# A change to a kernel

A Trainium2 kernel in raw Bass. Each change is traced through the code before it is run; then its result is given, and at the end why.

## The inputs

From the reference program:

~~~python
kernel_name = 'mk_adaln_d1_jaxref_r4_7e2388'
~~~

The reference program's inputs, by name, type and shape:

~~~text
L0_attn_query: float32 [4, 2048, 256]
L0_attn_Wq: float32 [256, 256]
L0_attn_Wk: float32 [256, 256]
L0_attn_Wv: float32 [256, 256]
L0_attn_Wo: float32 [256, 256]
L0_attn_lambda_q1: float32 [8]
L0_attn_lambda_k1: float32 [8]
L0_attn_lambda_q2: float32 [8]
L0_attn_lambda_k2: float32 [8]
L0_attn_subln_w: float32 [16]
L0_ffn_weight: float32 [256, 256]
L0_c: float32 [4, 256]
L0_wmod: float32 [256, 1536]
~~~

## The kernel

This version passes the check below. Parts that the changes do not touch are left out, as marked.

~~~python
from contextlib import ExitStack
import numpy as np
import concourse.bass as bass
from concourse import mybir
ALU = mybir.AluOpType
ACT = mybir.ActivationFunctionType
AX = mybir.AxisListType
F32 = mybir.dt.float32
BF16 = mybir.dt.bfloat16
P = 128
POLY = [0.7355579137802124, 2.0393989086151123, 2.827145576477051, 2.613037347793579, 1.8219317197799683]
LEAD = 1.3595123291015625
# ... lines 13 to 16 left out
ONE_PAIR = float(np.array([0x3F803F80], np.uint32).view(np.float32)[0])
# ... lines 18 to 20 left out
class Chain:
    def __init__(self, eng, sem, start, passed=None):
        self.eng, self.sem, self.start, self.count, self.passed = eng, sem, start, 0, passed
    def then(self, instruction):
        self.count += 1
        instruction.then_inc(self.sem, 1)
        self.eng.wait_ge(self.sem, self.start + self.count)
        if self.passed:
            self.eng.sem_inc(self.passed, 1)
def adaln_diff_attention(nc, x, wqT, wkT, wvT, woT, lq1, lk1, lq2, lk2, subln, wfT, cT, wmod, out):
    B, T, E = x.shape
    HD = lq1.shape[0]
    VD = 2 * HD
    NH = E // VD
    NS = 2 * NH
    NG = NS // 4
    CH = 512
    NC = T // CH
    NB = T // P
    BPC = CH // P
    EC = E // P
    PAIRS = 2
# ... lines 43 to 45 left out
    VW = 32
    PARTS = 3
    UNITS = NC * NB
    BODY = 2 * UNITS
    SEGS = 2 * NC
    GP = NG // 2
    assert GP == NC
    QK_ROWS = [(0, 0), (0, 1), (0, 2), (1, 0), (1, 1), (2, 0)]
# ... lines 54 to 60 stand in the diff
    MAX_SIZE = 256.0
    LAMBDA_INIT = float(0.8 - 0.6 * np.exp(-0.3 * 12))
    SCALING = float(np.float32(HD ** -0.5))
    EPS = 1e-5
    A_STEPS, E_STEPS = 8, 6
    PIECES = 4
# ... lines 67 to 72 stand in the diff
    def close(first):
        return [first + p for p in range(PIECES)]
# ... lines 75 to 84 left out
    def steps_of(body):
        b, gp = body // GP, body % GP
        turn = gp == GP - 1 and b < B - 1
        at = {}
# ... lines 89 to 120 left out
    def shares_below(n):
        if n <= 0:
            return 0
        k, at = divmod(n, PAIRS * NB)
# ... lines 125 to 128 left out
    RING_AT = {u: r for r, u in enumerate(RING)}
# ... lines 130 to 138 left out
    TAIL_E = [(NC - 2, i) for i in range(len(E_LAST[-1]), E_STEPS)] + [(NC - 1, i) for i in range(E_STEPS)]
    LAST_JOB = (B - 1) * NC
# ... lines 141 to 151 stand in the diff
    DMA = 16
    q_scr = nc.dram_tensor("q_scr", [B, E, ROWS, T], BF16, kind="Internal").ap()
    k_scr = nc.dram_tensor("k_scr", [B, E, ROWS, T], BF16, kind="Internal").ap()
    v_scr = nc.dram_tensor("v_scr", [B, NG, P, NB, 2 * VW], F32, kind="Internal").ap()
    m_scr = nc.dram_tensor("m_scr", [B, NS, PARTS, T], BF16, kind="Internal").ap()
    attn_scr = nc.dram_tensor("attn_scr", [B, E, T], F32, kind="Internal").ap()
    mod_scr = nc.dram_tensor("mod_scr", [B, 2, E], F32, kind="Internal").ap()
    with ExitStack() as ctx:
        def sb(name, shape, dt=F32):
            return ctx.enter_context(nc.sbuf_tensor(name, shape, dt))
        def sem(name):
            return ctx.enter_context(nc.semaphore(name))
# ... lines 164 to 168 left out
        wmod_sb = sb("wmod_sb", [P, EC, 6 * E])
# ... lines 170 to 186 left out
        keys = [sb(f"keys{i}", [P, PAIRS, T], BF16) for i in range(2)]
        queries = [sb(f"queries{i}", [P, PAIRS, T], BF16) for i in range(2)]
        values = [sb(f"values{i}", [P, NB, 2, VW]) for i in range(2)]
        probs = sb("probs", [P, PRING, PAIRS, 2, CH])
# ... lines 191 to 206 left out
        a_x = sb("a_x", [P, BPC, E])
        stats = sb("stats", [P, BPC, 6])
        moments = sb("moments", [P, BPC, 2])
        a_ve = sb("a_ve", [P, BPC])
        a_rstd = sb("a_rstd", [P, BPC])
        normed = sb("normed", [P, BPC, E])
        a_hT = sb("a_hT", [P, EC, CH])
        a_qk = sb("a_qk", [P, 4, CH])
# ... lines 215 to 220 left out
        a_v = sb("a_v", [P, NG, BPC, 2, VW])
        e_attn = sb("e_attn", [P, EC, CH])
        e_x = sb("e_x", [P, BPC, E])
# ... lines 224 to 228 left out
        e_rstd = sb("e_rstd", [P, BPC])
        e_hT = sb("e_hT", [P, EC, CH])
        e_y = sb("e_y", [P, BPC, E])
# ... lines 232 to 239 left out
        m_cols = sb("m_cols", [P, NB, NS])
        m_split = sb("m_split", [P, NB, NS, PARTS], BF16)
# ... lines 242 to 247 stand in the diff
        slots = [ps[:, 2 * s:2 * s + 2, :] for s in range(SLOTS)]
        pv = ps[:, 6, :]
        def slot_of(body, n):
            return (body * 2 * BODY + n) % SLOTS
        def place_of(body, s):
            return (s % 2, s // 2) if body == LAST else (s // NC, s % NC)
        def probs_of(unit):
            return d_probs if shared_unit(unit) else probs[:, RING_AT[unit] % PRING, :, :, :]
        aux = ps[:, 7, :]
        sp_passed, pool_passed, pe_passed, dve_passed = (sem(f"{e}_passed") for e in ("sp", "pool", "pe", "dve"))
        consts_set = sem("consts_set")
        c_loaded = sem("c_loaded")
        wmod_rest_loaded = sem("wmod_rest_loaded")
# ... lines 261 to 265 left out
        late_product = sem("late_product")
        p_turned = sem("p_turned")
        p_turned_read = sem("p_turned_read")
        p_projected = sem("p_projected")
        p_projected_read = sem("p_projected_read")
        p_bounded = sem("p_bounded")
        p_valued = sem("p_valued")
        p_valued_read = sem("p_valued_read")
        p_head = sem("p_head")
        p_rest_done = sem("p_rest_done")
        p_middle = sem("p_middle")
# ... lines 277 to 282 stand in the diff
        start_chain = sem("start_chain")
        silu_done = sem("silu_done")
# ... lines 285 to 290 left out
        a_loaded = sem("a_loaded")
        a_var = sem("a_var")
        a_rstd_done = sem("a_rstd_done")
        a_normed = sem("a_normed")
# ... lines 295 to 297 left out
        a_split = sem("a_split")
        a_pool_chain = sem("a_pool_chain")
        a_chain = sem("a_chain")
# ... lines 301 to 326 left out
        group_loaded = [sem(f"group_loaded{i}") for i in range(2)]
        scores_ready = sem("scores_ready")
        exp_done = sem("exp_done")
# ... lines 330 to 340 left out
        block = ctx.enter_context(nc.Block())
        @block.sync
# ... lines 343 to 348 stand in the diff
                    part = QK_ROWS[first]
                    if i < 2:
# ... lines 351 to 353 left out
                    sp.dma_start((q_scr, k_scr)[i // 2][bass.ds(b, 1), c * P:(c + 1) * P, first:first + n, bass.ds(tc * CH, CH)].rearrange("o p r t -> p (o r) t"),
                                 src).then_inc(stored, DMA)
            def store_v(b, tc, stored):
                sp.dma_start(v_scr[bass.ds(b, 1), :, :, bass.ds(tc * BPC, BPC), :].rearrange("o g p n w -> p (o g) (n w)"),
                             a_v[:, :, :, :, :].rearrange("p g n h w -> p g (n h w)")).then_inc(stored, DMA)
            def a_store_qk(job, b, tc, i):
                sp.wait_ge(a_split, (job + 1) * 4 + i + 1)
# ... lines 361 to 366 left out
            def e_loads(b, tc):
                for c in range(EC):
                    sp.dma_start(e_attn[:, c, :], attn_scr[bass.ds(b, 1), c * P:(c + 1) * P, bass.ds(tc * CH, CH)].rearrange("o p t -> p (o t)")).then_inc(e_loaded, DMA)
                sp.dma_start(e_x[:, :, :], x[bass.ds(b, 1), bass.ds(tc * CH, CH), :].rearrange("o (n p) e -> p (o n) e", p=P)).then_inc(e_loaded, DMA)
            def e_modulation(b):
                for i in range(2):
                    sp.dma_start(e_gate[:, i, :], mod_scr[bass.ds(b, 1), i, :].broadcast_to([P, E])).then_inc(e_mod_loaded, DMA)
# ... lines 374 to 376 left out
            def rows_of(b, g, buf, loaded, t=slice(0, T)):
                for half in range(2):
                    for tile, scr in ((queries[buf], q_scr), (keys[buf], k_scr)):
                        src = scr[bass.ds(b, 1), bass.ds(g * 4 * HD + half * 2 * HD, 2 * HD), :, t]
                        sp.dma_start(tile[64 * half:64 * half + KQ, :, t], src.rearrange("o (s d) r t -> (d r) (o s) t", d=HD)).then_inc(loaded, DMA)
# ... lines 382 to 390 stand in the diff
                sp.dma_start(values[buf][:, :, :, :].rearrange("p n h w -> p n (h w)"),
                             src.rearrange("o u p n w -> p (o u n) w")).then_inc(group_loaded[buf], DMA)
            def maxima_rows(b, g, buf, loaded):
                for half in range(2):
                    at = 64 * half + KQ
                    src = m_scr[bass.ds(b, 1), bass.ds(g * 4 + half * 2, 2), :, :]
# ... lines 397 to 440 stand in the diff
            sp.wait_ge(m_stored, NC * DMA)
            exact_runs = sp.alloc_register("sp_exact_runs")
            sp.reg_mov(exact_runs, 0)
            for b in range(B):
                sp.wait_ge(m_flag_set, b + 1)
# ... lines 446 to 452 stand in the diff
                    rows_of(b, 0, 0, m_rows_loaded)
# ... lines 454 to 459 left out
                for gp in range(GP):
                    body = b * GP + gp
                    turn = gp == GP - 1 and b < B - 1
# ... lines 463 to 470 left out
                    elif b == B - 1 and gp == 2:
# ... lines 472 to 475 left out
                    for s in range(SEGS):
                        if b < B - 1:
# ... lines 478 to 481 left out
                            if s == 5 and body + 1 < (B - 1) * GP:
# ... lines 483 to 489 stand in the diff
                                e_store(b - 1, gp, (body - GP + 1) * E_STEPS)
                        elif gp < 2:
# ... lines 492 to 496 left out
                        elif body == LAST:
# ... lines 498 to 510 left out
                        if s == NC:
                            if gp < GP - 1:
                                sp.wait_ge(pv_done, PRING + body * BODY + UNITS)
                                group_rows(b, gp * 2 + 2, 0)
                                group_maxima(b, gp * 2 + 2, 0)
                            if turn:
                                a_wait(body + 1)
                                sp.wait_ge(pv_done, PRING + body * BODY + UNITS)
                                group_rows(b + 1, 0, 0)
                sp.wait_ge(seg_stored, (b + 1) * (GP * SEGS * DMA))
            e_loads(B - 1, NC - 1)
            for tc in (NC - 2, NC - 1):
                e_store(B - 1, tc, (LAST_JOB + tc + 1) * E_STEPS)
# ... lines 524 to 530 stand in the diff
                                    pattern=[[-1, P]], channel_multiplier=1).then_inc(ident_set, 1)
# ... lines 532 to 536 left out
                                    pattern=[[-HD, NS // EC]], channel_multiplier=1).then_inc(ident_set, 1)
# ... lines 538 to 548 stand in the diff
            def a_split_parts(job, i):
                src = a_qk[:, i, :]
                link = Chain(pool, a_pool_chain, (job - NC) * 12 + i * 3)
# ... lines 552 to 555 left out
                link.then(nc.gpsimd.tensor_tensor(a_rest[:, :], src, a_parts[:, i, 0, :], ALU.subtract))
                link.then(nc.gpsimd.tensor_copy(a_parts[:, i, 1, :], a_rest[:, :]))
                nc.gpsimd.tensor_tensor(a_parts[:, i, 2, :], a_rest[:, :], a_parts[:, i, 1, :], ALU.subtract).then_inc(a_split, 1)
                pool.wait_ge(a_split, (job + 1) * 4 + i + 1)
            def e_power(job):
# ... lines 561 to 588 stand in the diff
            a_power(NC)
            for body in range(B * GP):
                b, gp = body // GP, body % GP
                for s in range(SEGS):
                    if b < B - 1:
# ... lines 594 to 597 left out
                        if s == SEGS - 1 and body + 1 < (B - 1) * GP:
                            a_power(body + 1 + NC)
                        if b > 0 and s == 4:
                            e_power(body - GP)
# ... lines 602 to 609 left out
        def _(act):
# ... lines 611 to 614 left out
            def turned(tc):
                if tc == 0:
                    act.wait_ge(cols_done, 1)
# ... lines 618 to 648 stand in the diff
            for k in range(NC):
                act.wait_ge(m_product, CRIT + 1 + k + 1)
                nc.scalar.activation(m_parts[:, k * CH:(k + 1) * CH], ps[0:PARTS * NS, k, :], ACT.Copy).then_inc(p_maxima, 1)
            for body in range(B * GP):
                for n in range(2 * BODY):
                    unit = body * BODY + n // PAIRS
                    if shared_block(body * (2 * BODY) + n):
# ... lines 656 to 659 left out
                    elif n % PAIRS == 0:
# ... lines 661 to 664 left out
        def _(pe):
            def columns(kinds, bank):
                for n, kind in enumerate(kinds):
# ... lines 668 to 672 left out
            pe.wait_ge(wmod_loaded, DMA)
            pe.wait_ge(silu_done, 1)
            columns((0, 1), ps[:, 7, :]).then_inc(cols_product, 1)
# ... lines 676 to 702 left out
            def e_whole(job, i):
# ... lines 704 to 707 left out
                elif (job - LAST_JOB, i) == TAIL_E[1]:
                    pe.wait_ge(pv_read, B * GP * SEGS + 1)
# ... lines 710 to 721 left out
            def m_step(m, i, bank=aux):
                if i == 0:
                    pe.wait_ge(m_open, m + 1)
                if i < M_BOUNDS:
                    for blk in range(M_BLOCKS * i, min(M_BLOCKS * (i + 1), NB)):
                        for c in range(EC):
                            at = (blk % M_BLOCKS) * (NS * BOX) + c * (NS // EC) * BOX
                            for sign in range(2):
                                last = nc.tensor.matmul(bank[:, at:at + (NS // EC) * BOX], q_sign[:, c, sign, blk * P:(blk + 1) * P],
                                                        box_w[:, c, sign, :, :].rearrange("p h k -> p (h k)"), start=(sign == 0), stop=(sign == 1))
                elif i == CRIT:
                    pe.wait_ge(m_crit_done, m + 1)
                    last = nc.tensor.transpose(bank[0:1, 0:P], m_crit[:, 0:1], ident[:, :])
                else:
                    pe.wait_ge(m_split_done, m + 1)
                    last = m_transposes(i - CRIT - 1, bank)
                last.then_inc(m_product, 1)
            def scores(body, u, n):
# ... lines 740 to 745 left out
                for half in range(2):
                    at = 64 * half
# ... lines 748 to 765 left out
            def turn(tc):
                pe.wait_ge(a_normed, tc + 1)
                for i in range(EC):
                    if tc > 0:
                        pe.wait_ge(p_turned_read, (tc - 1) * EC + i + 1)
                    for p in range(PIECES):
                        last = a_piece(i, p, ps[:, i, :])
                    last.then_inc(p_turned, 1)
            turn(0)
# ... lines 775 to 783 stand in the diff
                if tc < NC - 1:
                    turn(tc + 1)
                for j in range(2):
                    if tc > 0:
                        pe.wait_ge(p_valued_read, (tc - 1) * 2 + j + 1)
                    for p in range(PIECES):
# ... lines 790 to 810 stand in the diff
            pe.wait_ge(out_loaded, 2 * DMA)
# ... lines 812 to 814 left out
            for b in range(B):
# ... lines 816 to 819 left out
                with nc.body(f"pe_exact_{b}", valid_engines=[pe.engine]):
                    if b > 0:
                        for u in body_sums(b * GP - 1)[BODY - LAG:]:
                            weighted(b * GP - 1, u)
# ... lines 824 to 826 left out
                    pe.wait_ge(pv_read, b * (GP * SEGS) + 1)
                    with pe.Fori(0, NG) as g:
                        pe.wait_ge(m_rows_loaded, (runs * EXACT_LOADS + (g + 1) * ROW_LOADS) * DMA)
                        for n in range(4 * NB):
                            head, blk = n // NB, n % NB
                            pair, at = head // 2, 64 * (head % 2)
                            pe.wait_ge(m_reduced, (runs * NG + g) * (4 * NB) + n + 1)
# ... lines 834 to 837 left out
                    wait_alone(pe, m_reduced, (runs + 1) * NG * (4 * NB) + 2, pe_passed)
# ... lines 839 to 848 left out
                for gp in range(GP):
                    body = b * GP + gp
# ... lines 851 to 857 stand in the diff
                        for n in (PAIRS * u, PAIRS * u + 1):
# ... lines 859 to 861 left out
                        elif gp > 0:
                            weighted(body - 1, sums_before[u - LAG])
                        elif b > 0:
# ... lines 865 to 868 left out
                        kind, job, i, p = steps[u]
# ... lines 870 to 880 left out
                        elif kind == "a":
                            if i == 0 and p == 0:
                                pe.wait_ge(a_normed, job + 1)
# ... lines 884 to 904 left out
        def _(dve):
            V = nc.vector
            def norm_stats(link, src, ve, var_sem):
                for n in range(BPC):
                    last = V.bn_stats(stats[:, n, :], src[:, n, :])
                link.then(last)
                for n in range(BPC):
                    last = V.bn_aggr(moments[:, n, :], stats[:, n, :])
                link.then(last)
                V.tensor_scalar(ve[:, :], moments[:, :, 1], EPS, None, ALU.add).then_inc(var_sem, 1)
            def norm_apply(src, rstd, rstd_sem, job, done):
                dve.wait_ge(rstd_sem, job + 1)
                for n in range(BPC):
# ... lines 918 to 927 stand in the diff
            link.then(V.reciprocal(c_exp[:, :, :], c_exp[:, :, :]))
# ... lines 929 to 932 left out
            V.memset(m_worst[:, :], 0.0).then_inc(a_split, 4)
# ... lines 934 to 940 left out
            def columns(first, bank):
                two = bank[:, 0:2 * EC * B].rearrange("p (k i b) -> p k i b", k=2, i=EC)
                V.tensor_copy(cols_sb[:, first, :, :], two[:, 0, :, :])
                V.tensor_scalar(cols_sb[:, first + 1, :, :], two[:, 1, :, :], 1.0, None, ALU.add).then_inc(cols_done, 1)
            dve.wait_ge(cols_product, 1)
            columns(0, ps[:, 7, :])
            def bounds(i, tc):
                src, at, c = a_qk[:, i, :], slice(tc, tc + 1), i % 2
                if i < 2:
                    for sign, op in enumerate((ALU.max, ALU.min)):
                        V.tensor_scalar(q_sign[:, c, sign, tc * CH:(tc + 1) * CH], src, 0.0, None, op)
# ... lines 952 to 970 stand in the diff
                if i >= 2:
                    last = V.tensor_reduce(a_sum[:, i - 2, tc:tc + 1], a_qk[:, i, :], axis=AX.X, op=ALU.add)
                last.then_inc(a_bounded, 1)
                dve.wait_ge(a_bounded, (job - NC) * 4 + i + 1)
            def a_evacuate(job, i, m, tc, bank=aux):
                if 2 <= i < 6:
                    dve.wait_ge(a_split, job * 4 + i - 1)
# ... lines 978 to 1033 left out
            def segment_sums(body, s):
# ... lines 1035 to 1047 left out
                V.tensor_scalar(seg_ms[:, :], seg_ss[0:64, :], 1.0 / VD, EPS, ALU.mult, ALU.add).then_inc(seg_ms_done, 1)
            def segment_norms(body, s):
                dve.wait_ge(seg_rs_done, body * SEGS + s + 1)
                V.tensor_tensor(seg_n[:, :, :], seg_d[:, :, :], seg_rs[:, :].rearrange("p (c o) -> p c o", o=1).broadcast_to([64, NQ, VD]), ALU.mult).then_inc(s_chain_n, 1)
# ... lines 1052 to 1079 left out
            def m_evacuate(link, m, i, bank=aux):
                dve.wait_ge(m_product, m * M_STEPS + i + 1)
                if i < M_BOUNDS:
                    first, over = M_BLOCKS * i, min(M_BLOCKS * (i + 1), NB)
                    bound = bank[:, 0:(over - first) * NS * BOX].rearrange("p (h k) -> p h k", k=BOX)
                    cols = m_cols[:, first:over, :].rearrange("p i h -> p (i h)")
                    link.then(V.tensor_reduce(cols, bound[:, :, 0:NC], axis=AX.X, op=ALU.max))
                    V.tensor_tensor(m_slack[:, first * NS:over * NS], cols, bound[:, :, NC], ALU.subtract).then_inc(m_evacuated, 1)
                    if i == M_BOUNDS - 1:
                        dve.wait_ge(m_evacuated, m * M_STEPS + M_BOUNDS)
                        link.then(V.tensor_reduce(m_crit[:, 2:3], m_slack[:, :], axis=AX.X, op=ALU.max))
                        V.tensor_tensor(m_crit[:, 0:1], m_crit[:, 1:2], m_crit[:, 2:3], ALU.max).then_inc(m_crit_done, 1)
                        maxima_split(link, m_split_done)
                elif i == CRIT:
                    V.tensor_reduce(m_worst[:, :], bank[0:1, 0:P], axis=AX.X, op=ALU.max).then_inc(m_evacuated, 1)
                    dve.wait_ge(m_evacuated, m * M_STEPS + CRIT + 1)
                    V.tensor_scalar(m_flag[:, :], m_worst[:, :], MAX_SLACK, None, ALU.is_gt).then_inc(m_flag_set, 1)
                else:
                    k = i - CRIT - 1
                    V.tensor_copy(m_parts[:, k * CH:(k + 1) * CH], bank[0:PARTS * NS, :]).then_inc(m_evacuated, 1)
            def maxima_split(link, done):
                link.then(V.tensor_scalar(m_rest, m_cols[:, :, :], -1.0, HEADROOM, ALU.mult, ALU.add))
                link.then(V.tensor_copy(m_split[:, :, :, 0], m_rest))
                link.then(V.tensor_tensor(m_rest, m_rest, m_split[:, :, :, 0], ALU.subtract))
                link.then(V.tensor_copy(m_split[:, :, :, 1], m_rest))
                V.tensor_tensor(m_split[:, :, :, 2], m_rest, m_split[:, :, :, 1], ALU.subtract).then_inc(done, 1)
            for tc in range(NC):
                if tc < NC - 1:
                    a_stats(tc + 1)
                first_bounds(tc, 0)
# ... lines 1110 to 1122 stand in the diff
                    dve.wait_ge(small_loaded, 5 * DMA)
# ... lines 1124 to 1132 stand in the diff
            link.then(V.tensor_scalar(w_scale[:, :], ps[:, 6, 2 * EC * B:2 * EC * B + 1], 1.0 / (E * E), 1e-5, ALU.mult, ALU.max))
            columns(2, ps[:, 6, :])
            V.tensor_copy(mod_sb[:, :, :].rearrange("b k e -> b (k e)"), ps[0:B, 7, :])
            dve.wait_ge(lam_exp_done, 1)
            link.then(V.tensor_scalar(coef[:, :], lam_exp[:, 1:2], lam_exp[:, 0:1], -LAMBDA_INIT, ALU.subtract, ALU.add))
# ... lines 1138 to 1141 left out
            for kind in range(2):
                link.then(V.scalar_tensor_tensor(gate_abs[:, :], mod_sb[:, kind, :], -1.0, mod_sb[:, kind, :], ALU.mult, ALU.max))
# ... lines 1144 to 1152 left out
            dve.wait_ge(p_v_stored, NC * DMA)
# ... lines 1154 to 1156 left out
            for b in range(B):
                dve.wait_ge(m_flag_set, b + 1)
                exact = dve.value_load(m_flag[0:1, 0:1], min_val=0, max_val=1)
                with dve.If(exact > 0):
                    runs = dve.snap(exact_runs, min_val=0, max_val=B - 1)
                    with dve.Fori(0, NG) as g:
                        for n in range(4 * NB):
                            head, blk = n // NB, n % NB
                            shead = 2 * (head % 2) + head // 2
                            wait_alone(dve, m_scores, (runs * NG + g) * (4 * NB) + n + 1, dve_passed)
                            V.tensor_reduce(m_cols[:, blk, bass.ds(g * 4 + shead, 1)], ps[:, 4 * (n % 2):4 * (n % 2) + 4, :], axis=AX.XY, op=ALU.max).then_inc(m_reduced, 1)
                    wait_alone(dve, m_reduced, (runs + 1) * NG * (4 * NB) + 2, dve_passed)
                    maxima_split(Chain(dve, exact_chain, runs * P_LINKS, dve_passed), exact_split)
                    dve.wait_ge(m_stored, (b + 1) * (NC * DMA))
                    for k in range(NC):
                        wait_alone(dve, exact_product, runs * NC + k + 1, dve_passed)
                        V.tensor_copy(m_parts[:, k * CH:(k + 1) * CH], aux[0:PARTS * NS, :]).then_inc(exact_evacuated, 1)
# ... lines 1174 to 1177 left out
                for gp in range(GP):
                    body = b * GP + gp
                    steps, followed = steps_of(body), None
                    for u in range(BODY):
# ... lines 1182 to 1185 left out
                        if u in steps and steps[u][3] == PIECES - 1:
                            kind, job, i, p = steps[u]
# ... lines 1188 to 1241 left out
~~~

## The check

Each version is built for the chip and then run in the instruction-level simulator with its race detector on. The run must end, and the outputs must be finite and agree with the reference within bounds. A version can fail by a data race, a semaphore race, a deadlock, NaN or inf, wrong values, a read of memory that it has not written, or a refusal by the build. The simulator fills memory that was never written with NaN and refuses most reads of bytes that still belong to an earlier tile.

## Change 1, to the kernel above

~~~diff
--- before.py
+++ after.py
@@ -54,7 +54,8 @@
     ROWS = len(QK_ROWS)
     ROW_RUNS = [(0, 3), (3, 2), (5, 1)]
     KQ = HD * ROWS
-    KS_ROWS = 64
+    KS_ROWS = KQ + PARTS
+    FIRST_TILES = (2, 3, 0, 1)
     BOX = NC + 1
     HEADROOM = 20.0
     MAX_SLACK = 80.0
@@ -67,6 +68,7 @@
     HALF = NB // 2
     M_BLOCKS = 3
     M_BOUNDS = -(-NB // M_BLOCKS)
+    FIRST_BANKS = (0, 1, 4, 5, 2, 3, 4)
     M_STEPS = M_BOUNDS + NC + 1
     CRIT = M_BOUNDS
     LAST = B * GP - 1
@@ -141,11 +143,11 @@
     SPLITS = {1: (0,), 2: (1, 2), 3: (3,)}
     M_LINKS = 2 + 4 + M_BOUNDS + 1 + P_LINKS
     GROUP_LOADS = 2 * 2 + 2 + 1
-    FIRST_LOADS, TURN_LOADS = NC * (2 * 2 + 1) + 4, 2 * 2 + 1 + 4
+    CHUNK_LOADS, TURN_LOADS = 2 * 2 + 1, 2 * 2 + 1 + 4
     def loads_of(buf, body):
         if buf == 1:
             return (body + 1) * GROUP_LOADS
-        return sum(FIRST_LOADS if k == 0 else TURN_LOADS if k % GP == 0 else GROUP_LOADS for k in range(body + 1))
+        return sum(TURN_LOADS if k % GP == 0 else GROUP_LOADS for k in range(1, body + 1))
     ROW_LOADS = 2 * 2
     EXACT_LOADS = (NG + 1) * ROW_LOADS + NC + 2
     A_STORES = 4 * len(ROW_RUNS) + 1
@@ -242,6 +244,7 @@
         m_rest = w_low[:, :, :].rearrange("p c (n s) -> p (c n) s", s=NS)
         m_parts = wmod_sb[0:PARTS * NS, :, :].rearrange("p c f -> p (c f)").bitcast(BF16)[:, 0:T]
         p_hT = (a_hT, e_hT)
+        p_x = (a_x, e_x)
         p_rest = (a_rest[:, :], e_tmp[:, :, :].rearrange("p n e -> p (n e)"))
         p_parts = (a_parts, probs[:, 0:2, :, :, :].rearrange("p u r h c -> p (u r h c)").bitcast(BF16)[:, 0:4 * PARTS * CH].rearrange("p (i k t) -> p i k t", i=4, k=PARTS))
         ps = ctx.enter_context(nc.psum_tensor("ps", [P, 8, 512], F32))
@@ -277,6 +280,9 @@
         p_stored = [sem(f"p_stored{i}") for i in range(2)]
         p_v_stored = sem("p_v_stored")
         p_maxima = sem("p_maxima")
+        p_x_loaded = [sem(f"p_x_loaded{i}") for i in range(2)]
+        p_rows_loaded = [sem(f"p_rows_loaded{i}") for i in range(NC)]
+        p_maxima_loaded = [sem(f"p_maxima_loaded{i}") for i in range(NC)]
         ident_set = sem("ident_set")
         wmod_loaded = sem("wmod_loaded")
         c_exp_done = sem("c_exp_done")
@@ -343,6 +349,8 @@
         def _(sp):
             def a_load(b, tc):
                 sp.dma_start(a_x[:, :, :], x[bass.ds(b, 1), bass.ds(tc * CH, CH), :].rearrange("o (n p) e -> p (o n) e", p=P)).then_inc(a_loaded, DMA)
+            def p_load(tc):
+                sp.dma_start(p_x[tc % 2][:, :, :], x[0:1, tc * CH:(tc + 1) * CH, :].rearrange("o (n p) e -> p (o n) e", p=P)).then_inc(p_x_loaded[tc % 2], DMA)
             def store_qk(parts, b, tc, i, stored):
                 c = i % 2
                 for first, n in ROW_RUNS:
@@ -382,9 +390,9 @@
             def first_rows(tc):
                 sp.wait_ge(p_stored[tc % 2], (tc // 2 + 1) * (4 * len(ROW_RUNS) * DMA))
                 sp.wait_ge(p_v_stored, (tc + 1) * DMA)
-                rows_of(0, 0, 0, group_loaded[0], slice(tc * CH, (tc + 1) * CH))
+                rows_of(0, 0, 0, p_rows_loaded[tc], slice(tc * CH, (tc + 1) * CH))
                 sp.dma_start(values[0][:, tc * BPC:(tc + 1) * BPC, :, :].rearrange("p n h w -> p n (h w)"),
-                             v_scr[0:1, 0:1, :, tc * BPC:(tc + 1) * BPC, :].rearrange("o u p n w -> p (o u n) w")).then_inc(group_loaded[0], DMA)
+                             v_scr[0:1, 0:1, :, tc * BPC:(tc + 1) * BPC, :].rearrange("o u p n w -> p (o u n) w")).then_inc(p_rows_loaded[tc], DMA)
             def group_rows(b, g, buf):
                 rows_of(b, g, buf, group_loaded[buf])
                 src = v_scr[bass.ds(b, 1), bass.ds(g, 1), :, :, :]
@@ -397,44 +405,50 @@
                     sp.dma_start(queries[buf][at:at + PARTS, :, :], src.rearrange("o s i t -> (o i) s t")).then_inc(loaded, DMA)
             def group_maxima(b, g, buf):
                 maxima_rows(b, g, buf, group_loaded[buf])
-            def first_maxima():
+            def first_maxima(loaded, t=slice(0, T)):
                 for half in range(2):
                     at = 64 * half + KQ
                     for s in range(PAIRS):
                         head = half * 2 + s
-                        sp.dma_start(queries[0][at:at + PARTS, s, :], m_parts[head * PARTS:(head + 1) * PARTS, :]).then_inc(group_loaded[0], DMA)
+                        sp.dma_start(queries[0][at:at + PARTS, s, t], m_parts[head * PARTS:(head + 1) * PARTS, t]).then_inc(loaded, DMA)
             def m_store(b, stored):
                 for k in range(NC):
                     at = slice(k * CH, (k + 1) * CH)
                     sp.dma_start(m_scr[bass.ds(b, 1), :, :, at].rearrange("o h i t -> (o h i) t"), m_parts[:, at]).then_inc(stored, DMA)
             sp.dma_start(c_sb[:, :, :], cT.rearrange("(c p) b -> p c b", p=P)).then_inc(c_loaded, DMA)
-            a_load(0, 0)
-            for first, over, loaded in ((0, 2 * E, wmod_loaded), (2 * E, 6 * E, wmod_rest_loaded)):
-                sp.dma_start(wmod_sb[:, :, first:over], wmod[:, first:over].rearrange("(c p) f -> p c f", p=P)).then_inc(loaded, DMA)
+            p_load(0)
+            sp.dma_start(wmod_sb[:, :, 0:2 * E], wmod[:, 0:2 * E].rearrange("(c p) f -> p c f", p=P)).then_inc(wmod_loaded, DMA)
+            p_load(1)
+            sp.dma_start(wmod_sb[:, :, 2 * E:6 * E], wmod[:, 2 * E:6 * E].rearrange("(c p) f -> p c f", p=P)).then_inc(wmod_rest_loaded, DMA)
             for w, src in ((wf, wfT), (wo, woT)):
                 sp.dma_start(w[:, :, :], src.rearrange("(c p) f -> p c f", p=P)).then_inc(out_loaded, DMA)
             for i, v in enumerate((lq1, lk1, lq2, lk2)):
                 sp.dma_start(lam_in[:, i, :], v.rearrange("(o d) -> o d", o=1).broadcast_to([P, HD])).then_inc(small_loaded, DMA)
             sp.dma_start(subln_sb[:, :], subln.rearrange("(o d) -> o d", o=1).broadcast_to([64, VD])).then_inc(small_loaded, DMA)
-            sp.wait_ge(a_normed, 1)
-            a_load(0, 1)
-            sp.wait_ge(consts_set, 8)
             for tc in range(NC):
-                for i in range(4):
-                    sp.wait_ge(a_split, (tc + 1) * 4 + i + 1)
+                if tc < NC - 1:
+                    sp.wait_ge(a_normed, tc + 1)
+                    if tc + 2 < NC:
+                        p_load(tc + 2)
+                    else:
+                        a_load(1, 0)
+                for p, i in enumerate(FIRST_TILES):
+                    sp.wait_ge(a_split, (tc + 1) * 4 + p + 1)
                     store_qk(p_parts[tc % 2], 0, tc, i, p_stored[tc % 2])
-                    if i == 1:
-                        if tc > 0:
-                            first_rows(tc - 1)
-                        if tc < NC - 1:
-                            sp.wait_ge(a_normed, tc + 2)
-                            a_load((tc + 2) // NC, (tc + 2) % NC)
+                    if p == 1 and tc > 0:
+                        if tc == 1:
+                            sp.wait_ge(consts_set, 2)
+                        first_rows(tc - 1)
                 sp.wait_ge(p_valued_read, 2 * (tc + 1))
                 store_v(0, tc, p_v_stored)
+            sp.wait_ge(p_maxima, 1)
+            first_maxima(p_maxima_loaded[0], slice(0, CH))
             first_rows(NC - 1)
-            sp.wait_ge(p_maxima, NC)
-            first_maxima()
+            for tc in range(1, NC):
+                sp.wait_ge(p_maxima, tc + 1)
+                first_maxima(p_maxima_loaded[tc], slice(tc * CH, (tc + 1) * CH))
             m_store(0, m_stored)
+            sp.wait_ge(consts_set, 6)
             sp.wait_ge(mod_done, 1)
             sp.dma_start(mod_scr, mod_sb[:, :, :]).then_inc(mod_stored, DMA)
             sp.wait_ge(mod_stored, DMA)
@@ -446,7 +460,12 @@
                 exact = sp.value_load(m_flag[0:1, 0:1], min_val=0, max_val=1)
                 with sp.If(exact > 0):
                     runs = sp.snap(exact_runs, min_val=0, max_val=B - 1)
-                    sp.wait_ge(group_loaded[0], loads_of(0, b * GP) * DMA)
+                    if b > 0:
+                        sp.wait_ge(group_loaded[0], loads_of(0, b * GP) * DMA)
+                    else:
+                        for tc in range(NC):
+                            sp.wait_ge(p_rows_loaded[tc], CHUNK_LOADS * DMA)
+                            sp.wait_ge(p_maxima_loaded[tc], 4 * DMA)
                     with sp.Fori(0, NG) as g:
                         rows_of(b, g, 0, m_rows_loaded)
                         wait_alone(sp, m_scores, (runs * NG + g + 1) * (4 * NB), sp_passed)
@@ -483,7 +502,7 @@
                                 a_load((body + 1) // GP + 1, (body + 1) % GP)
                             if s == 6 and turn:
                                 sp.wait_ge(m_evacuated, (b + 2) * M_STEPS)
-                                first_maxima()
+                                first_maxima(group_loaded[0])
                                 m_store(b + 1, m_stored)
                                 sp.wait_ge(m_stored, (b + 2) * (NC * DMA))
                             if s == 7 and b > 0:
@@ -524,7 +543,10 @@
             sp.wait_ge(e_stored, (B * NC + 1) * DMA)
         @block.gpsimd
         def _(pool):
+            def clear(tile, word):
+                nc.gpsimd.memset(tile[:, :, :].rearrange("p s t -> p (s t)").bitcast(F32), word).then_inc(consts_set, 1)
             nc.gpsimd.memset(neg_half[:, :], -0.5).then_inc(consts_set, 1)
+            clear(keys[0], ONE_PAIR)
             nc.gpsimd.memset(ident[:, :], 0.0).then_inc(ident_set, 1)
             pool.wait_ge(ident_set, 1)
             nc.gpsimd.affine_select(out=ident[:, :], in_=ident[:, :], compare_op=ALU.not_equal, fill=1.0, base=0,
@@ -538,11 +560,7 @@
             pool.wait_ge(ident_set, 5)
             nc.gpsimd.affine_select(out=head_mask[:, :], in_=head_mask[:, :], compare_op=ALU.is_ge, fill=0.0, base=HD - 1,
                                     pattern=[[HD, NS // EC]], channel_multiplier=-1).then_inc(ident_set, 1)
-            def clear(tile, word):
-                nc.gpsimd.memset(tile[:, :, :].rearrange("p s t -> p (s t)").bitcast(F32), word).then_inc(consts_set, 1)
-            clear(keys[0], ONE_PAIR)
-            clear(queries[0], 0.0)
-            pool.wait_ge(consts_set, 3)
+            pool.wait_ge(consts_set, 2)
             def a_power(job):
                 pool.wait_ge(a_var, job + 1)
                 nc.gpsimd.tensor_tensor(a_rstd[:, :], a_ve[:, :], neg_half[:, 0:BPC], ALU.pow).then_inc(a_rstd_done, 1)
@@ -561,28 +579,31 @@
                 pool.wait_ge(e_var, job + 1)
                 nc.gpsimd.tensor_tensor(e_rstd[:, :], e_ve[:, :], neg_half[:, 0:BPC], ALU.pow).then_inc(e_rstd_done, 1)
             a_power(0)
-            clear(keys[1], ONE_PAIR)
-            clear(queries[1], 0.0)
+            pool.wait_ge(a_normed, 1)
             nc.gpsimd.memset(a_v[:, :, :, :, :], 0.0).then_inc(consts_set, 1)
-            pool.wait_ge(consts_set, 6)
+            pool.wait_ge(consts_set, 3)
             nc.gpsimd.memset(a_v[:, :, :, :, VD:VD + 1], 1.0).then_inc(consts_set, 1)
             nc.gpsimd.memset(ones[:, :], 1.0).then_inc(consts_set, 1)
-            def rest(tc, i):
-                pool.wait_ge(p_head, tc * 4 + i + 1)
-                if tc * 4 + i >= 2:
-                    pool.wait_ge(a_split, 4 + tc * 4 + i - 1)
-                nc.gpsimd.tensor_tensor(p_rest[i % 2], a_qk[:, i, :], p_parts[tc % 2][:, i, 0, :], ALU.subtract).then_inc(p_rest_done, 1)
-            def low(tc, i):
-                pool.wait_ge(p_rest_done, tc * 4 + i + 1)
-                pool.wait_ge(p_middle, tc * 4 + i + 1)
-                nc.gpsimd.tensor_tensor(p_parts[tc % 2][:, i, 2, :], p_rest[i % 2], p_parts[tc % 2][:, i, 1, :], ALU.subtract).then_inc(a_split, 1)
+            a_power(1)
+            clear(keys[1], ONE_PAIR)
+            def rest(tc, p):
+                i = FIRST_TILES[p]
+                pool.wait_ge(p_head, tc * 4 + p + 1)
+                if tc * 4 + p >= 2:
+                    pool.wait_ge(a_split, 4 + tc * 4 + p - 1)
+                nc.gpsimd.tensor_tensor(p_rest[p % 2], a_qk[:, i, :], p_parts[tc % 2][:, i, 0, :], ALU.subtract).then_inc(p_rest_done, 1)
+            def low(tc, p):
+                i = FIRST_TILES[p]
+                pool.wait_ge(p_rest_done, tc * 4 + p + 1)
+                pool.wait_ge(p_middle, tc * 4 + p + 1)
+                nc.gpsimd.tensor_tensor(p_parts[tc % 2][:, i, 2, :], p_rest[p % 2], p_parts[tc % 2][:, i, 1, :], ALU.subtract).then_inc(a_split, 1)
             for tc in range(NC):
-                if tc < NC - 1:
+                if 0 < tc < NC - 1:
                     a_power(tc + 1)
                 rest(tc, 0)
-                for i in range(1, 4):
-                    rest(tc, i)
-                    low(tc, i - 1)
+                for p in range(1, 4):
+                    rest(tc, p)
+                    low(tc, p - 1)
                 low(tc, 3)
             pool.wait_ge(a_split, (NC + 1) * 4)
             pool.wait_ge(p_stored[0], 2 * (4 * len(ROW_RUNS) * DMA))
@@ -618,31 +639,43 @@
                 for i in range(EC):
                     act.wait_ge(p_turned, tc * EC + i + 1)
                     nc.scalar.activation(p_hT[tc % 2][:, i, :], ps[:, i, :], ACT.Identity, bias=cols_sb[:, 0, i, 0:1], scale=cols_sb[:, 1, i, 0:1]).then_inc(p_turned_read, 1)
-            def projected(tc, i):
-                act.wait_ge(p_projected, tc * 4 + i + 1)
+            def projected(tc, p):
+                i = FIRST_TILES[p]
+                act.wait_ge(p_projected, tc * 4 + p + 1)
                 if tc > 0:
-                    act.wait_ge(p_rest_done, (tc - 1) * 4 + i + 1)
-                    act.wait_ge(p_bounded, (tc - 1) * 4 + i + 1)
+                    act.wait_ge(p_rest_done, (tc - 1) * 4 + p + 1)
+                    act.wait_ge(p_bounded, (tc - 1) * 4 + p + 1)
                 if i < 2:
                     nc.scalar.activation(a_qk[:, i, :], ps[:, 2 + i, :], ACT.Copy, scale=SCALING).then_inc(p_projected_read, 1)
                 else:
                     nc.scalar.activation(a_qk[:, i, :], ps[:, 2 + i, :], ACT.Copy, accum_out=a_sum[:, i - 2, tc:tc + 1]).then_inc(p_projected_read, 1)
-                if tc > 1 and i == 0:
+                if tc > 1 and p == 0:
                     act.wait_ge(p_stored[tc % 2], 4 * len(ROW_RUNS) * DMA)
-                act.wait_ge(p_projected_read, tc * 4 + i + 1)
+                act.wait_ge(p_projected_read, tc * 4 + p + 1)
                 nc.scalar.activation(p_parts[tc % 2][:, i, 0, :], a_qk[:, i, :], ACT.Copy).then_inc(p_head, 1)
-            def middle(tc, i):
-                act.wait_ge(p_rest_done, tc * 4 + i + 1)
-                nc.scalar.activation(p_parts[tc % 2][:, i, 1, :], p_rest[i % 2], ACT.Copy).then_inc(p_middle, 1)
+            def middle(tc, p):
+                act.wait_ge(p_rest_done, tc * 4 + p + 1)
+                nc.scalar.activation(p_parts[tc % 2][:, FIRST_TILES[p], 1, :], p_rest[p % 2], ACT.Copy).then_inc(p_middle, 1)
+            def valued(tc):
+                if tc == 0:
+                    act.wait_ge(consts_set, 5)
+                else:
+                    act.wait_ge(p_v_stored, tc * DMA)
+                for j in range(2):
+                    act.wait_ge(p_valued, tc * 2 + j + 1)
+                    for n in range(2):
+                        last = nc.scalar.activation(a_v[:, :, 2 * j + n, :, 0:VD], ps[:, 6 + j, n * E:(n + 1) * E].rearrange("p (g h d) -> p g h d", g=NG, h=2), ACT.Copy)
+                    last.then_inc(p_valued_read, 1)
             turned(0)
             for tc in range(NC):
                 projected(tc, 0)
-                for i in range(1, 4):
-                    projected(tc, i)
-                    middle(tc, i - 1)
+                for p in range(1, 4):
+                    projected(tc, p)
+                    middle(tc, p - 1)
                 if tc < NC - 1:
                     turned(tc + 1)
                 middle(tc, 3)
+                valued(tc)
             act.wait_ge(lam_sum_done, 1)
             nc.scalar.activation(lam_exp[:, :], lam_sum[:, :], ACT.Exp).then_inc(lam_exp_done, 1)
             nc.scalar.activation(act_open[:, :], lam_sum[:, :], ACT.Exp).then_inc(exp_done, SLOTS)
@@ -775,9 +808,9 @@
             pe.wait_ge(qkv_loaded, 3 * DMA)
             for tc in range(NC):
                 pe.wait_ge(p_turned_read, (tc + 1) * EC)
-                for i in range(4):
+                for j, i in enumerate(FIRST_TILES):
                     if tc > 0:
-                        pe.wait_ge(p_projected_read, (tc - 1) * 4 + i + 1)
+                        pe.wait_ge(p_projected_read, (tc - 1) * 4 + j + 1)
                     for p in range(PIECES):
                         last = a_piece(2 + i, p, ps[:, 2 + i, :], p_hT[tc % 2])
                     last.then_inc(p_projected, 1)
@@ -790,21 +823,25 @@
                         last = a_piece(6 + j, p, ps[:, 6 + j, :], p_hT[tc % 2])
                     last.then_inc(p_valued, 1)
             for i in range(M_BOUNDS):
-                m_step(0, i, ps[:, i, :])
+                if i == NC:
+                    pe.wait_ge(p_bounded, NC * 4)
+                m_step(0, i, ps[:, FIRST_BANKS[i], :])
             skip_hint = pe.mark_branch_hint_location()
             pe.wait_ge(p_valued_read, NC * 2)
             pe.wait_ge(wmod_rest_loaded, DMA)
             pe.wait_ge(w_sum_done, 1)
-            pe.wait_ge(consts_set, 8)
+            pe.wait_ge(consts_set, 5)
             columns((3, 4), ps[:, 6, :])
             nc.tensor.matmul(ps[:, 6, 2 * EC * B:2 * EC * B + 1], ones[:, :], w_sum[:, :], start=True, stop=True)
-            for n, kind in enumerate((2, 5)):
+            def gate_rows(n, kind):
                 for c in range(EC):
                     last = nc.tensor.matmul(ps[0:B, 7, n * E:(n + 1) * E], silu[:, c, :], wmod_sb[:, c, kind * E:(kind + 1) * E], start=(c == 0), stop=(c == EC - 1))
-            last.then_inc(late_product, 1)
-            m_step(0, CRIT, ps[:, 4, :])
+                return last
+            m_step(0, CRIT, ps[:, FIRST_BANKS[CRIT], :])
+            gate_rows(0, 2)
             for k in range(NC):
                 m_step(0, CRIT + 1 + k, ps[:, k, :])
+            gate_rows(1, 5).then_inc(late_product, 1)
             pe.wait_ge(p_maxima, NC)
             pe.wait_ge(cols_done, 2)
             pe.wait_ge(setup_done, 1)
@@ -851,7 +888,11 @@
                     steps, before = steps_of(body), None
                     sums, sums_before = body_sums(body), body_sums(body - 1) if body else None
                     for u in range(BODY):
-                        if u % NB == 0 and place_of(body, u // NB)[1] == 0:
+                        if body == 0 and u < NB and u % BPC == 0:
+                            pe.wait_ge(p_rows_loaded[u // BPC], CHUNK_LOADS * DMA)
+                        if body == 0 and u < UNITS and u % NB == 0:
+                            pe.wait_ge(p_maxima_loaded[u // NB], 4 * DMA)
+                        elif u % NB == 0 and place_of(body, u // NB)[1] == 0:
                             pe.wait_ge(group_loaded[place_of(body, u // NB)[0]], loads_of(place_of(body, u // NB)[0], body) * DMA)
                         if u == BODY - HALF and gp == GP - 1 and b < B - 1:
                             skip_hint = pe.mark_branch_hint_location()
@@ -918,10 +959,13 @@
                     last = V.tensor_scalar(normed[:, n, :], src[:, n, :], moments[:, n, 0:1], rstd[:, n:n + 1], ALU.subtract, ALU.mult)
                 last.then_inc(done, 1)
             def a_stats(job):
-                dve.wait_ge(a_loaded, (job + 1) * DMA)
-                norm_stats(Chain(dve, a_chain, job * 2), a_x, a_ve, a_var)
+                if job < NC:
+                    dve.wait_ge(p_x_loaded[job % 2], (job // 2 + 1) * DMA)
+                else:
+                    dve.wait_ge(a_loaded, (job - NC + 1) * DMA)
+                norm_stats(Chain(dve, a_chain, job * 2), p_x[job % 2] if job < NC else a_x, a_ve, a_var)
             def a_apply(job):
-                norm_apply(a_x, a_rstd, a_rstd_done, job, a_normed)
+                norm_apply(p_x[job % 2] if job < NC else a_x, a_rstd, a_rstd_done, job, a_normed)
             link = Chain(dve, start_chain, 0)
             dve.wait_ge(c_exp_done, 1)
             link.then(V.tensor_scalar(c_exp[:, :, :], c_exp[:, :, :], 1.0, None, ALU.add))
@@ -952,19 +996,9 @@
                     return V.tensor_reduce(a_qabs[:, c, at], src, axis=AX.X, op=ALU.max, apply_absolute_value=True)
                 V.tensor_reduce(box[:, c, 0, at], src, axis=AX.X, op=ALU.max)
                 return V.tensor_reduce(box[:, c, 1, at], src, axis=AX.X, op=ALU.min)
-            def first_bounds(tc, i):
-                dve.wait_ge(p_projected_read, tc * 4 + i + 1)
-                bounds(i, tc).then_inc(p_bounded, 1)
-            def first_values(tc):
-                if tc == 0:
-                    dve.wait_ge(consts_set, 8)
-                else:
-                    dve.wait_ge(p_v_stored, tc * DMA)
-                for j in range(2):
-                    dve.wait_ge(p_valued, tc * 2 + j + 1)
-                    for n in range(2):
-                        last = V.tensor_copy(a_v[:, :, 2 * j + n, :, 0:VD], ps[:, 6 + j, n * E:(n + 1) * E].rearrange("p (g h d) -> p g h d", g=NG, h=2))
-                    last.then_inc(p_valued_read, 1)
+            def first_bounds(tc, p):
+                dve.wait_ge(p_projected_read, tc * 4 + p + 1)
+                bounds(FIRST_TILES[p], tc).then_inc(p_bounded, 1)
             def a_bounds(job, i, tc):
                 dve.wait_ge(a_evacuated, (job - NC) * A_STEPS + 3 + i)
                 last = bounds(i, tc)
@@ -1110,13 +1144,13 @@
                 if tc < NC - 1:
                     dve.wait_ge(p_turned, (tc + 1) * EC)
                     a_apply(tc + 1)
-                for i in range(1, 4):
-                    first_bounds(tc, i)
+                first_bounds(tc, 1)
                 if tc == NC - 1:
-                    dve.wait_ge(p_bounded, NC * 4)
+                    dve.wait_ge(p_bounded, (NC - 1) * 4 + 2)
                     dve.wait_ge(ident_set, 6)
                     mlink = m_means(0)
-                first_values(tc)
+                first_bounds(tc, 2)
+                first_bounds(tc, 3)
                 if tc == 1:
                     dve.wait_ge(out_loaded, 2 * DMA)
                     V.tensor_reduce(w_sum[:, :], wf[:, :, :], axis=AX.XY, op=ALU.add, apply_absolute_value=True).then_inc(w_sum_done, 1)
@@ -1124,9 +1158,10 @@
                     lam4 = lam_in[:, :, :].rearrange("p (i j) d -> p i j d", j=2)
                     link.then(V.tensor_tensor(lam_prod[:, :, :], lam4[:, :, 0, :], lam4[:, :, 1, :], ALU.mult))
                     V.tensor_reduce(lam_sum[:, :], lam_prod[:, :, :], axis=AX.X, op=ALU.add).then_inc(lam_sum_done, 1)
+            dve.wait_ge(p_bounded, NC * 4)
             m_sizes(mlink)
             for i in range(CRIT + 1):
-                m_evacuate(mlink, 0, i, ps[:, (0, 1, 2, 3, 4, 5, 4)[i], :])
+                m_evacuate(mlink, 0, i, ps[:, FIRST_BANKS[i], :])
             assert mlink.count == M_LINKS, mlink.count
             V.memset(m_mean[:, :], 0.0).then_inc(m_evacuated, NC)
             dve.wait_ge(late_product, 1)
~~~

### Trace

1. Hunks in order.
- KS_ROWS becomes KQ + PARTS; FIRST_TILES and FIRST_BANKS are new.
- FIRST_LOADS becomes CHUNK_LOADS; `loads_of(0, ·)` starts at k = 1.
- `p_x = (a_x, e_x)`; new semaphores p_x_loaded[2], p_rows_loaded[NC], p_maxima_loaded[NC].
- SP: p_load, permuted stores, per-chunk rows and maxima, consts_set waits of 2 and 6, exact-branch waits.
- Pool: clears of queries dropped, keys[0] earlier, keys[1] later and now behind a_v, a_power(1) hoisted, rest/low permuted.
- Act: projected/middle permuted, `valued` added for a_v.
- PE: permuted projections, banks 0,1,4,5,2,3,4 for the bounds, gate_rows split, body 0 waits.
- DVE: a_stats on p_x, first_values removed, m_means earlier, p_bounded wait before m_sizes.

2. Sizes. Two E columns fill a 512 bank and `a_qk` has four tiles, so E = 256, EC = 2. The fit of 64 * half + KQ suggests HD = 8: KQ = 48, NS = 32, NG = 8, GP = NC = 4, T = 2048, NB = 16, BPC = 4, UNITS = 64, BODY = 128. M_BOUNDS = 6, CRIT = 6; FIRST_BANKS has seven entries, enough for index 6.

3. Do unwritten query rows get read? rows_of writes rows 0..47 and 64..111; first_maxima writes 48..50 and 112..114. With KS_ROWS = 51 a scores product needs 0..50 and 64..114. Keys rows 48..50 hold ONE_PAIR from `clear`. The scores body is left out; by its name KS_ROWS sets this extent. The start partitions 0 and 64 stay legal row tiles. Rows 51..63 lose their writer and, on this reading, their reader.

4. consts_set, all from Pool: neg_half 1, keys[0] 2, a_v zeros 3, a_v ones 4, ones 5, keys[1] 6. SP waits 2 before first_rows(0) writes keys[0]. Act waits 5 before writing a_v, so store_v, which waits p_valued_read, also follows the ones column. PE waits 5 for `ones`. SP waits 6 before the body-loop loads into keys[1]. Any waiter for 8 would hang; every printed one has been changed.

5. x loads. Job 0 uses a_x, job 1 e_x. SP at tc = 0 waits a_normed 1, loads job 2 into a_x; tc = 1 waits 2, loads job 3 into e_x; tc = 2 waits 3, then a_load(1,0) overwrites a_x after job 2 was normalised. DVE waits p_x_loaded[job % 2] at 16, 16, 32, 32; job 4 waits a_loaded 16. Never are two loads in flight on one of these semaphores. A later e_x load on SP follows a_split 20, which follows a_normed 4.

6. Can the prologue lock? Pool waits a_normed 1 after a_power(0); DVE a_apply(0) needs only that. Pool a_power(1) wants a_var 2, which DVE posts from a_stats(1) at tc = 0, fed by p_load(1). DVE a_apply(1) releases PE turn(1), then PE values(0), then Act valued(0). Act turned(1) precedes middle(0,3), and PE turn(1) waits for no middle. SP store_v(0) then runs. For tc = 2, valued(2) wants p_v_stored 32, given by store_v(1), which wants valued(1). For tc = 3 it wants 48, given by store_v(2). PE values(tc) wants p_valued_read of tc - 1, earlier on Act. The chain advances on every trip.

7. Permutation. Position p maps to tile 2, 3, 0, 1 on PE, Act, Pool, SP and DVE alike. p_rest[p % 2] is reused after a_split 4 + 4tc + p - 1, meaning low of p - 2 is complete. Act overwrites a_qk tile FIRST_TILES[p] after p_rest_done and p_bounded of the same position in the earlier trip. p_parts reuse at p = 0 waits for all 12 stores (192).
The unchanged `dve.wait_ge(a_split, job * 4 + i - 1)` gives 17 for tile 0 of job 4, though tile 0 is now finished at 19. Does DVE overwrite a_qk early? `dve.wait_ge(p_v_stored, NC * DMA)` stands before the main loop, and store_v(0,3) follows SP's wait for a_split 20. That transitive order covers all four tiles.

8. Early bounds. DVE waits p_bounded 14: positions 0 and 1 at tc = 3, the key tiles, which `a_sum` and `box` come from. That also implies p_projected_read 14, so banks 4 and 5 are read out. PE bounds i = 0..3 use banks 0,1,4,5 and blocks 0..11, tokens below 1536; DVE meanwhile writes q_sign from 1536 up. At i = 4 (blocks 12..14, bank 2) PE waits p_bounded 16, which frees banks 2 and 3 too. Banks 0 and 1 were freed by p_turned_read 8. m_means is left out; its inputs by name are key sums. m_sizes, the user of a_qabs, has its own wait for 16.

9. CRIT uses bank 4 after m_crit_done, after every bound is evacuated; transposes go to banks 0..3 after m_split_done. DVE evacuates with the same FIRST_BANKS index. PE writes banks 6 and 7 only after p_valued_read 8, so Act has left them.

10. m_parts aliases wmod_sb: 2048 bf16 are 1024 words, c = 0 and f below 1024, kinds 0..3. Does Act overwrite a gate row still needed? gate_rows(0, 2) reads f 512..767 before the first transpose, whose m_product releases Act. The PSUM page in the Trainium skill has matmuls completing in program order. gate_rows(1, 5) reads f from 1280, outside the alias. Its start clears bits in bank 7, not data, so the first half survives. late_product is on the last matmul, and no transpose waits for DVE work after it.

11. Act valued replaces DVE copies: fp32 PSUM to SBUF, legal. valued(tc) waits p_v_stored tc * 16 before overwriting a_v. DVE's later a_v writes follow p_v_stored 64.

12. Body 0. Each p_rows_loaded gets 4 + 1 = 5 DMAs, matching CHUNK_LOADS; each p_maxima_loaded gets 4. PE waits rows 0..3 at u = 0,4,8,12 and maxima 0..3 at u = 0,16,32,48. At u = 64 the elif takes place (1,0) and waits group_loaded[1]. Query chunk 1, first used at u = 16, was awaited at u = 4. For body 1 loads_of(0,1) = 7, for body 4 it is 7 + 7 + 7 + 9 = 30, matching what goes to group_loaded[0].

13. SP tail: p_maxima 1 before first_rows(3). PE, DVE and Act reach it from wmod_rest, out and small loads and store_v(2), all issued earlier, so no cycle forms. Act's later chunks of m_parts are disjoint columns from the DMA in flight. The exact branch at b = 0 waits all rows and maxima, then reuses queries[0].

14. Weighing. No printed line yields a fault. The riskiest access is m_parts over wmod_sb beside the gate products, closed by `gate_rows(0, 2)` standing before the transposes; next is the a_qk reuse, closed by the p_v_stored wait. Residual doubt lies in the left-out scores, m_means and any hidden consts_set waiter. The forecast is that the version passes.

Verdict before the run: it passes the check (chance of passing: 83 in 100).

### Result

The version failed with a data race.

~~~text
RaceCondition: Single-core race (core 0)
WRITE(probs) without proper synchronization with prior op READ(probs) that updates p_stored1 to 336, but this WRITE only waited on p_stored1 >= 192. The prior op is SDMA packets on HWDGE queue of SP (qSPDynamicHW) engines 0,1,2,3,4,5,6,7,8,9,10,11,12,13,14,15 (#77 on engine 0).
Prior Instruction I-157 :  SP DMACopy out=[dt.bfloat16@q_scr_set+11776:[[12288, 128], [1, 512]]] in=[dt.bfloat16@probs_set+1024:[[16384, 128], [1, 512]]] queue=qSPDynamicHW mode=Copy oob_is_err=True cce_op=AluOpType.bypass single_packet=False ant_dge_precooked=True  update:S[p_stored1]+=16
Current Instruction I-2472 : ACT Activation wait:S[scores_ready]>=1 out=[dt.float32@probs_set:[[8192, 128], [1, 1024]]] in=[dt.float32@ps_set:[[4096, 128], [1, 1024]], 0, 1, 0] func=ActivationFunctionType.Exp  update:S[exp_done]++1
~~~

## Trying a fix

`p_parts[1]` lies in `probs[:, 0:2, ...]`. An SP store of it may still read `probs` when ACT's first `Exp` writes there. Each trip posts 12 stores, 192; those of tc = 1 and tc = 3 make 384 on `p_stored[1]`. The prior store's 336 is the ninth of tc = 3, while the ACT write follows only 192, from `projected(3, 0)`. Formerly every load of `group_loaded[0]`, the tc = 3 rows included, preceded the first score, and `first_rows(3)` had waited for 384. The change's `p_rows_loaded[u // BPC]` asks only for chunk 0 at u = 0, and `first_maxima(p_maxima_loaded[0], ...)` precedes `first_rows(NC - 1)`. ACT needs the full 384 before its exponentials. Waiting at the writer keeps chunked loading; `a_parts` already has Pool's wait on `p_stored[0]`.

~~~diff
--- before.py
+++ after.py
@@ -683,4 +683,5 @@
                 act.wait_ge(m_product, CRIT + 1 + k + 1)
                 nc.scalar.activation(m_parts[:, k * CH:(k + 1) * CH], ps[0:PARTS * NS, k, :], ACT.Copy).then_inc(p_maxima, 1)
+            act.wait_ge(p_stored[1], 2 * (4 * len(ROW_RUNS) * DMA))
             for body in range(B * GP):
                 for n in range(2 * BODY):
~~~

The wait asks for 384, exactly what the 24 stores post, so every read of `probs` by a store has ended before ACT's first exponential. It cannot lock: SP issues those stores after `a_split` 20, whose ACT work stands earlier. No semaphore or memory is added. The remaining risk is another buffer, possibly `d_probs` or one in left-out lines, that also relied on the old full `group_loaded[0]` wait. A pass is likely. Chance of passing: 82 in 100.

The patched version passed the check.

The run confirms that the added ACT wait cures the fault; the patched version was not run on a chip. What it gives up is an overlap: no exponential in that loop on ACT starts while the last stores from `p_parts[1]` still read. Chunked loading stays. The forecast's "SP issues those stores after `a_split` 20" fits only the last tile of tc = 3; the earlier tiles there need 17, 18 and 19. Its "ACT's first exponential" holds only for the body loop: the two `ACT.Exp` lines that read `lam_sum` stand before the added wait, and by their printed outputs they write `lam_exp` and `act_open`. Its risk about `d_probs` was a guess at left-out lines.

## Why change 1 failed

The rule comes from the message and the DMA page of the Trainium skill: issue order is no completion, only the full semaphore count is. What protected these lines before was PE's first group wait, whose `FIRST_LOADS` counted, among others, loads that SP issued only after `first_rows(NC - 1)` had seen every store from the view finish. A chip could store probabilities as low query parts; how likely the timing is was not run.

The trace in hindsight. Step 12 stopped short. It rightly counted 5 and 4 DMAs for the new semaphores and matched them to PE's waits, but never asked what else the removed whole-group wait had ordered. Step 7 closed reuse with "p_parts reuse at p = 0 waits for all 12 stores (192)". That covers tc = 3 overwriting tc = 1, but not the stores of tc = 3 against the next writer of those bytes. Step 13 noted `p_maxima` 1 before `first_rows(3)` and looked only for a cycle and for `m_parts` overlap. Step 10 followed the `m_parts` alias, yet no step followed the alias printed in the unchanged line `p_parts = (a_parts, probs[:, 0:2, ...`, and so step 14 ranked the wrong risks. Its "No printed line yields a fault" and its forecast of a pass were false.

Printed code would have shown it: `first_rows` waits `(tc // 2 + 1) * (4 * len(ROW_RUNS) * DMA)`, which on `p_stored[1]` is the full count only for tc = 3, and neither load awaited at u = 0 is issued after that call. The patched version adds one wait and passed.

To carry over. When one wait on a whole group is split into per-chunk waits, list everything the old count ordered transitively, and for each buffer, aliases included, that is written once the first chunk's wait has passed, check that some wait still puts the last earlier access to its bytes before that write.
